# A change to a kernel

A Trainium2 kernel in raw Bass. Each change is traced through the code before it is run; then its result is given, and at the end why.

## The inputs

From the reference program:

~~~python
kernel_name = 'mk_adaln_attn_ffn_d1_seqx_r4_2db937'
~~~

The reference program's inputs, by name, type and shape:

~~~text
x: float32 [32, 64, 1024]
cond_128: float32 [32, 128]
fside_S_0: float32 [64]
L0_cond_W0: float32 [128, 128]
L0_cond_b0: float32 [128]
L0_cond_W1: float32 [128, 128]
L0_cond_b1: float32 [128]
L0_cond_W2: float32 [128, 8]
L0_cond_b2: float32 [8]
L0_cond_weight: float32 [8, 64, 64, 1]
L0_cond_bias_k: float32 [8, 64]
L0_attn_w_attn: float32 [3072, 1024]
L0_attn_w_proj: float32 [1024, 1024]
L0_attn_adapter_wte: float32 [10, 1024]
L0_attn_gating: float32 [1]
L0_cond2_weight: float32 [64, 16, 9]
L0_cond2_c_weight: float32 [64, 128]
L0_ffn_W_base: float32 [1024, 1024]
L0_ffn_b_base: float32 [1024]
L0_ffn_W_router: float32 [8, 1024]
L0_ffn_A: float32 [8, 16, 1024]
L0_ffn_B: float32 [8, 1024, 16]
~~~

## The kernel

This version passes the check below. Parts that the changes do not touch are left out, as marked.

~~~python
from contextlib import ExitStack
import numpy as np
import concourse.bass as bass
from concourse import mybir
F32 = mybir.dt.float32
F32R = mybir.dt.float32r
U32 = mybir.dt.uint32
ALU = mybir.AluOpType
ACT = mybir.ActivationFunctionType
AX = mybir.AxisListType.X
ds = bass.ds
P = 128
NB, NC, L = 32, 64, 1024
TOK = NB * NC
HD = 32
GH = P // HD
NG = L // P
UT = 512
NU = TOK // UT
UB = UT // NC
UP = UB // 2
KC = L // P
NP = NB // 2
NA = 10
NE, RANK = 8, 16
NM = 8
OB = NC * NM // P
TAPS, CG = 9, 16
PH = 8
CONV = NC // CG
NF = L + NE * RANK + NE
SCALE = 1.0 / float(np.sqrt(HD))
ASCALE = 1.0 / float(np.sqrt(L))
LORA_SCALE = 32 / RANK
HALF_SWAP = [(i + HD // 2) % HD for i in range(HD)]
Q_, K_, V_ = 0, 1, 2
MLP_COLS = (NB, P, 1, P, 1, NM, NC)
MIX_COLS = (OB * NC, OB, P // NM)
DMA_RING = 1024
def wait(eng, sem, value):
    if not isinstance(value, int) or value > 0:
        eng.wait_ge(sem, value)
def split_passes(hi_l, lo_l, hi_r, lo_r):
    return ((hi_l, hi_r), (hi_l, lo_r), (lo_l, hi_r))
class Space:
    def __init__(self, nc, prefix, at):
        self.nc, self.prefix, self.at = nc, prefix, at
    def take(self, name, shape, dt=F32):
        t = self.nc.alloc_sbuf_tensor_at(f"{self.prefix}_{name}", shape, dt, offset=self.at)
        self.at += -(-int(np.prod(shape[1:])) * 4 // 32) * 32
        return t
def split_columns(t, widths):
    ends = np.cumsum(widths)
    return [t[:, int(e - w):int(e)] for w, e in zip(widths, ends)]
def mixing(nc, ctx, d, psum, z, z_f, ctx_dram, first_weights, at):
    wst, whi, wlo, whi_f, w_in, w_hi, w_lo = first_weights
    NX = UP
    DC = 3
    bank = [psum[:, 512 * i:512 * (i + 1)] for i in range(8)]
    sb = Space(nc, "m", at).take
    def sem(name):
        return ctx.enter_context(nc.semaphore(name))
# ... lines 63 to 74 left out
    att = sb("att", [NB, NM])
# ... lines 76 to 106 left out
    NCONST = 4
    zbank = [bank[6 - 2 * j:8 - 2 * j] for j in range(NX)]
    agg_psum, aggb_psum = bank[2:4], bank[0:2]
    def turns(eng, turn, between=None):
        turn(0)
        if between:
            between()
        for it in range(1, NP // NX):
            turn(it)
# ... lines 116 to 133 left out
    def tensor(pe):
        pe.wait_ge(mlp_in, 16)
        pe.matmul(bank[0][:, 0:NB], w0, condT, start=True, stop=True).then_inc(mlp_mm, 1)
        pe.matmul(bank[1][0:NB, 2 * NB:2 * NB + NC], condT, cwT, start=True, stop=True).then_inc(ctx_mm, 1)
        pe.wait_ge(mlp_act, 1)
        pe.matmul(bank[0][:, 64:64 + NB], w1, h0[:], start=True, stop=True).then_inc(mlp_mm, 1)
        pe.wait_ge(mlp_act, 2)
        pe.wait_ge(consts, 16 * NCONST)
        pe.wait_ge(ones_set, 1)
        pe.matmul(bank[0][0:NB, 128:128 + NM], h1[:], w2, start=True, stop=False)
        pe.matmul(bank[0][0:NB, 128:128 + NM], ones[0:1, 0:NB], b2[:], start=False, stop=True).then_inc(mlp_mm, 1)
        pe.wait_ge(soft, 5)
        pe.matmul(bank[1][:, 0:NB], att_wide[:].rearrange("b o k -> b (o k)"), ident[:], start=True, stop=True
                  ).then_inc(att_turned, 1)
        pe.wait_ge(att_spread, 1)
        for n in range(OB):
# ... lines 150 to 153 left out
            if n % 2:
                mm.then_inc(agg_mm, 1)
        pe.wait_ge(bias_wide, 1)
        for n in range(OB):
            wait(pe, aggb_copied[n % 2], n // 2)
            pe.matmul(aggb_psum[n % 2][:], biask_wide[:, n, :], att_sel[:].rearrange("p b o i -> p (b o i)"),
                      start=True, stop=True).then_inc(aggb_mm, 1)
        pe.wait_ge(agg_copied, 4)
        def turn(it):
            for j in range(NX):
# ... lines 164 to 168 left out
                for c in range(KC):
                    mm = pe.matmul(zbank[j][c // 4][:, (c % 4) * P:(c % 4 + 1) * P],
                                   xbuf[j][:, c * P:(c + 1) * P],
                                   aggT[:, ds(it * NX + j, 1), :, :].rearrange("p a b o -> p (a b o)"),
                                   start=True, stop=True)
                mm.then_inc(z_mm[j], 1)
        turns(pe, turn)
    def z_place(z, it, j, part, c0, c1):
        return z[:, ds(it, 1), part, c0:c1, j * P:(j + 1) * P].rearrange("p a c t -> p (a c) t")
    def agg_copy(copy, q, b):
        return copy(aggT[NC * b:NC * (b + 1), :, b, 32 * q:32 * q + 32].rearrange("p b o -> p o b"),
                    agg_psum[q][NC * b:NC * (b + 1), :].rearrange("p (o b) -> p o b", b=NP))
    def bias_copy(copy, n):
        o = P // NM
        return copy(aggb[:].rearrange("p (i b o) -> p b o i", b=2, o=NC)[:, :, n * o:(n + 1) * o, :],
                    aggb_psum[n % 2][:].rearrange("p (b o i) -> p b o i", b=2, i=NP))
    def scalar(act):
# ... lines 186 to 188 left out
        act.wait_ge(soft, 2)
        act.activation(att[:], att[:], ACT.Exp).then_inc(soft_exp, 1)
        act.wait_ge(agg_mm, 1)
        act.wait_ge(cleared, 1)
        for b in range(2):
            agg_copy(lambda o, i: act.activation(o, i, ACT.Copy), 0, b).then_inc(agg_copied, 1)
        for n in range(1, OB, 2):
            act.wait_ge(aggb_mm, n + 1)
            bias_copy(lambda o, i: act.activation(o, i, ACT.Copy), n).then_inc(aggb_copied[1], 1)
        def split_weights():
            act.wait_ge(w_in, 16)
            for x in (K_, Q_, V_):
                act.activation(whi[:, :, x, :], wst[:, :, x, :], ACT.Copy).then_inc(w_hi[x], 1)
        def turn(it):
            for j in range(NX):
                act.wait_ge(z_sum[j], it + 1)
                act.activation(z_place(z, it, j, 0, 0, KC), zt[j][:], ACT.Copy).then_inc(z_hi[j], 1)
        turns(act, turn, split_weights)
    def z_lo(eng, it, j, c0, c1):
        return eng.tensor_tensor(z_place(z, it, j, 1, c0, c1), zt[j][:, c0:c1, :], z_place(z_f, it, j, 0, c0, c1),
                                 ALU.subtract)
    def gpsimd(pool):
        pool.memset(aggT[:], 0.0).then_inc(cleared, 1)
        def turn(it):
            for j in range(NX):
                pool.wait_ge(z_hi[j], it + 1)
                z_lo(pool, it, j, DC, KC).then_inc(z_lo_pool[j], 1)
        turns(pool, turn)
    def vector(dve):
# ... lines 218 to 221 left out
        dve.wait_ge(ctx_mm, 1)
        dve.tensor_tensor(ctx_bias[:], bank[1][0:NB, 2 * NB:2 * NB + NC], fside[:], ALU.add).then_inc(ctx_set, 1)
        dve.wait_ge(mlp_mm, 3)
        dve.reduce_max(stat[:, 0:1], bank[0][0:NB, 128:128 + NM], AX).then_inc(soft, 1)
        dve.wait_ge(soft, 1)
        dve.tensor_scalar(att[:], bank[0][0:NB, 128:128 + NM], stat[:, 0:1], None, ALU.subtract).then_inc(soft, 1)
        dve.wait_ge(soft_exp, 1)
        dve.reduce_sum(stat[:, 1:2], att[:], AX).then_inc(soft, 1)
        dve.wait_ge(soft, 3)
        dve.reciprocal(stat[:, 2:3], stat[:, 1:2]).then_inc(soft, 1)
# ... lines 232 to 249 left out
        def split_weights(names):
            for x in names:
                dve.wait_ge(w_hi[x], 1)
                dve.tensor_tensor(wlo[:, :, x, :], wst[:, :, x, :], whi_f[:, :, x, :], ALU.subtract
                                  ).then_inc(w_lo[x], 1)
        def make_lo(it, j):
            dve.wait_ge(z_hi[j], it + 1)
            z_lo(dve, it, j, 0, DC).then_inc(z_lo_dve[j], 1)
# ... lines 258 to 277 left out
def program(nc, d, psum, z, zbase, y_dram, x1_dram, ctx_dram, weights, out):
    wst, whi, wlo, whi_f, w_in, w_hi, w_lo = weights
    bank = [psum[:, 512 * i:512 * (i + 1)] for i in range(8)]
    with ExitStack() as ctx:
        def sem(name):
            return ctx.enter_context(nc.semaphore(name))
        Z = 2 * KC * UT * 4
# ... lines 285 to 305 left out
        adapters.at = max(adapters.at, front.at)
        both = Space(nc, "", adapters.at)
# ... lines 308 to 325 left out
        vbd = sb("vbd", [P, UP, 2, 2, 2 * HD])
        prob = [sb(f"prob{t}", [P, 8, NC]) for t in range(2)]
        pT = [sb(f"pT{t}", [P, UP, P]) for t in range(2)]
# ... lines 329 to 342 left out
        ysb = sb("ysb", [P, UT])
# ... lines 344 to 363 left out
        NST = 3
        wf_raw = [raw0[:], raw1[:], raw2[:]]
        PL = 5
        WF_DVE = (2, 5, 7)
        bS, bPT, bY, bAD, bQ, bK, bV = bank[0:2], bank[2], bank[3], bank[4], bank[5], bank[6], bank[7]
        AKT, AVS = 2 * P, 3 * P
        AR = GH * NA
        bF, bC, bP, bT = psum[:, 0:3 * 512], psum[:, 3 * 512:5 * 512], psum[:, 5 * 512:7 * 512], psum[:, 7 * 512:8 * 512]
        CW = 388
        cuts = [(512 * i, CW * i, min(CW * (i + 1), NF)) for i in range(3)]
        HID = 512 * 2 + L - 2 * CW
# ... lines 375 to 379 left out
        turned = {Q_: sem("a_q_turned"), K_: sem("a_k_turned")}
# ... lines 381 to 401 left out
        ainv = sem("a_ainv")
        agated = sem("a_agated")
        aprobs = sem("a_aprobs")
        a_tr = sem("a_a_tr")
        aT_copied = sem("a_aT_copied")
        akv_mm = sem("a_akv_mm")
        akv_copied = sem("a_akv_copied")
        avs_set = sem("a_avs_set")
        avh_set = sem("a_avh_set")
        aweighted = sem("a_aweighted")
        aprob_hi = sem("a_aprob_hi")
        ak_tr = sem("a_ak_tr")
        akbd_set = sem("a_akbd_set")
        avbd_set = sem("a_avbd_set")
        y_mm = sem("a_y_mm")
        y_copied = sem("a_y_copied")
        y_out = sem("a_y_out")
        NCONST, NCLEAR, NFCONST = 10, 5, 3
        fconsts = sem("f_consts")
        edges = sem("f_edges")
        wp_in = sem("f_wp_in")
        wp_hi = sem("f_wp_hi")
        wp_lo_pool = sem("f_wp_lo_pool")
        wp_lo_dve = sem("f_wp_lo_dve")
        wf_in = [sem(f"f_wf_in{i}") for i in range(NST)]
        wf_hi_set = sem("f_wf_hi")
        wf_lo_pool = sem("f_wf_lo_pool")
        wf_lo_dve = sem("f_wf_lo_dve")
        ctxb_in = sem("f_ctxb_in")
        y_in = sem("f_y_in")
        y_hi = sem("f_y_hi")
# ... lines 433 to 460 left out
            nc, ctx, d, psum, z, z[:, :, :, :, :].bitcast(F32), ctx_dram, weights, adapters_at)
        mix_sync, mix_gpsimd, mix_tensor, mix_scalar, mix_vector = parts
        def wait_z(eng, units):
            eng.wait_ge(z_lo_pool[UP - 1], units)
            eng.wait_ge(z_lo_dve[UP - 1], units)
        block = ctx.enter_context(nc.Block())
        def first(g, u):
            return isinstance(g, int) and g == 0 and u == 0
        def last(g):
            return isinstance(g, int) and g == NG - 1
        def refill(g, u):
            return u == NU - 1 and not last(g)
        def wf_lo_count(i):
            made = [k for k in range(i + 1) if (k in WF_DVE) == (i in WF_DVE)]
            return (wf_lo_dve if i in WF_DVE else wf_lo_pool), len(made)
        @block.sync
        def _(sp):
            mix_sync(sp)
            wait_z(sp, NU)
            for dst, src in ((wte, "wteT"), (cosT, "cos"), (sinT, "sin"), (mask, "mask"), (ident, "ident"),
                             (gate, "gate"), (asel, "asel"), (amask, "amask"), (afold, "afold"), (alow, "alow")):
                sp.dma_start(dst[:], d[src]).then_inc(consts, 16)
            for dst, src in ((iota, "iota"), (loraB, "loraB"), (toep, "toep")):
                sp.dma_start(dst[:], d[src]).then_inc(fconsts, 16)
            def store_y(g, u):
                sp.wait_ge(y_copied, NU * g + u + 1)
                sp.dma_start(y_dram[u * UP:(u + 1) * UP, :, ds(g, 1), :].rearrange("i p a t -> p i (a t)"),
                             ysb[:].rearrange("p (i t) -> p i t", i=UP)).then_inc(y_out, 16)
            def load_wf(i):
                if i >= NST:
                    sp.wait_ge(*wf_lo_count(i - NST))
                sp.dma_start(wf_raw[i % NST], d["wffnT"][i]).then_inc(wf_in[i % NST], 16)
            def load_y(p):
                wait(sp, y_lo, p)
                sp.dma_start(yst[:], y_dram[ds(p, 1)].rearrange("a p k t -> p (a k) t")).then_inc(y_in, 16)
            def load_x(p):
                wait(sp, x1_set, p)
                sp.dma_start(xt[:], d["x"][ds(p * 2, 2)].rearrange("b c l -> (b c) l")).then_inc(x_in, 16)
            def early(u):
                if u == 1:
                    sp.wait_ge(mm_done[V_], NU * (NG - 1) + 1)
                    for c in range(KC):
                        sp.dma_start(wp_raw[:, c, :], d["wprojT"][c]).then_inc(wp_in, 16)
                if u == NU - 1:
                    sp.wait_ge(wp_lo_pool, PL)
                    sp.wait_ge(y_out, 16 * (NU * (NG - 1) + 1))
                    load_y(0)
                    load_x(0)
                    sp.wait_ge(wp_lo_dve, KC - PL)
                    load_wf(0)
            def unit_step(g, u):
                if last(g):
                    early(u)
                if not first(g, u):
                    store_y(*((g, u - 1) if u else (g - 1, NU - 1)))
                if u == 2 and not last(g):
                    for x in (Q_, K_, V_):
                        sp.wait_ge(w_lo[x], g + 1)
                    sp.dma_start(wst[:], d["wqkvT"][ds(g + 1, 1)].rearrange("a p k x c -> p (a k) x c")
                                 ).then_inc(w_in, 16)
            def put_aside(p):
                sp.wait_ge(x1_set, p + 1)
                sp.dma_start(x1_dram[ds(p, 1)].rearrange("a t l -> (a t) l"), x1[:]).then_inc(x1_out, 16)
            def spread(p):
                sp.wait_ge(x1_out, 16 * (p + 1))
                wait(sp, conv_mm, 2 * p)
                for f in range(PH):
                    q, u = (f - TAPS // 2) % PH, int(f < TAPS // 2)
                    sp.dma_start(x8[CG * f:CG * (f + 1), :, u:u + L // PH],
                                 x1_dram[ds(p, 1)].rearrange("a (g c) (q m) -> (a c) g q m", c=CG, q=PH)[:, :, q, :]
                                 ).then_inc(x8_in, 16)
            def store_out(p):
                sp.wait_ge(out_set, p + 1)
                sp.dma_start(out[ds(p * 2, 2)].rearrange("b c l -> (b c) l"), osb[:]).then_inc(stored, 16)
            for n in range(NG * NU):
                unit_step(n // NU, n % NU)
            sp.wait_ge(scores, 2 * NG * NU)
            sp.wait_ge(ascores, NG * NU)
            for i in range(1, NST + 1):
                load_wf(i)
# ... lines 541 to 550 left out
            load_x(1)
            sp.wait_ge(y_out, 16 * NG * NU)
            sp.dma_start(bbase[:], d["bbase"]).then_inc(bbase_in, 16)
            load_y(2)
            put_aside(1)
            spread(1)
            def pair_step(p, ahead):
                if ahead >= 2:
                    load_x(p + 2)
                if ahead >= 3:
                    load_y(p + 3)
                store_out(p)
                if ahead >= 2:
                    put_aside(p + 2)
                    spread(p + 2)
# ... lines 566 to 569 left out
        def _(pool):
            mix_gpsimd(pool)
            wait_z(pool, NU)
            for t in (kbd, vbd, akbd):
                pool.memset(t[:], 0.0).then_inc(cleared, 1)
            for t in (wte2, aprob):
                pool.memset(t[:].bitcast(F32), 0.0).then_inc(cleared, 1)
            pool.wait_ge(mm_done[V_], NU * NG - 1)
            for c in range(PL):
                pool.wait_ge(wp_hi, c + 1)
                pool.tensor_tensor(wplo[:, c, :], wp_raw[:, c, :], wphi[:, c, :].bitcast(F32), ALU.subtract
                                   ).then_inc(wp_lo_pool, 1)
            for i in range(KC):
                if i not in WF_DVE:
                    pool.wait_ge(wf_hi_set, i + 1)
                    pool.tensor_tensor(wflo[:, i, :], wf_raw[i % NST], wfhi[:, i, :].bitcast(F32), ALU.subtract
                                       ).then_inc(wf_lo_pool, 1)
            pool.wait_ge(fconsts, 16 * NFCONST)
            def add_bias(p):
                pool.wait_ge(x1_set, p + 1)
                wait(pool, out_set, p)
                pool.tensor_tensor(x1b[:].rearrange("p (m q) -> p q m", q=PH), x1[:].rearrange("p (q m) -> p q m", q=PH),
                                   bbase[:].rearrange("p (m q) -> p q m", q=PH), ALU.add).then_inc(x1b_set, 1)
            def pair_step(p, ahead):
                if ahead >= 1:
                    add_bias(p + 1)
            pool.wait_ge(wf_lo_pool, KC - len(WF_DVE))
            pool.wait_ge(bbase_in, 16)
            add_bias(0)
            for p in range(NP):
                pair_step(p, min(3, NP - 1 - p))
        @block.tensor
        def _(pe):
            mix_tensor(pe)
            def attend_scores(m, groups):
                pe.wait_ge(rotated[Q_], m + 1)
                pe.wait_ge(kbd_set, m + 1)
                wait(pe, aT_copied, m)
                wait(pe, pT_copied, 2 * m)
                wait(pe, ashifted, m)
                pe.wait_ge(akbd_set, groups)
                pe.wait_ge(avs_set, groups)
                for i in range(UP):
                    for b in range(2):
                        mm = pe.matmul(bAD[NC * b:NC * (b + 1), i * GH * NA:(i + 1) * GH * NA],
                                       qr[:, (2 * i + b) * NC:(2 * i + b + 1) * NC],
                                       akbd[:].rearrange("p h a -> p (h a)"), start=True, stop=True)
                mm.then_inc(ascores, 1)
                for s in range(UP):
                    for b in range(2):
                        for t in range(2):
                            heads = slice(2 * HD * t, 2 * HD * (t + 1))
                            mm = pe.matmul(bS[t][NC * b:NC * b + NC, s * 2 * NC:(s + 1) * 2 * NC],
                                           qr[heads, (2 * s + b) * NC:(2 * s + b + 1) * NC],
                                           kbd[heads, 2 * s + b, :, :].rearrange("p h k -> p (h k)"),
                                           start=True, stop=True)
                            if s == UP - 1 and b == 1:
                                mm.then_inc(scores, 1)
            def attend_transposes(m):
                pe.wait_ge(aprobs, m + 1)
                for i in range(UP):
                    tr = pe.transpose(bS[0][:, i * P:(i + 1) * P], aprob[:, i, :].bitcast(F32),
                                      ident[:])
                tr.then_inc(a_tr, 1)
                wait(pe, pT_copied, 2 * m)
                for t, dst in ((0, bPT), (1, bS[1])):
                    pe.wait_ge(probs, 2 * m + t + 1)
                    for j in range(4):
                        tr = pe.transpose(dst[:, j * P:(j + 1) * P],
                                          prob[t][:, 2 * j:2 * j + 2, :].rearrange("p h k -> p (h k)"), ident[:])
                    tr.then_inc(p_tr, 1)
            def attend_values(m, groups):
                pe.wait_ge(aT_copied, m + 1)
                pe.wait_ge(avbd_set, groups)
                wait(pe, y_copied, m)
                pe.matmul(bY[:], avbd[:], aT[:], start=True, stop=True)
                pe.wait_ge(vbd_set, m + 1)
                pe.wait_ge(pT_copied, 2 * m + 2)
                for s in range(UP):
                    for b in range(2):
                        for hp in range(2):
                            mm = pe.matmul(bY[2 * HD * hp:2 * HD * (hp + 1), (2 * s + b) * NC:(2 * s + b + 1) * NC],
                                           vbd[:, s, b, hp, :], pT[hp][:, s, NC * b:NC * b + NC],
                                           start=False, stop=True, skip_group_check=True)
                mm.then_inc(y_mm, 1)
            def turn_adapter(g):
                pe.wait_ge(akv_copied, g + 1)
                pe.matmul(bAD[:, AVS:AVS + P], asel[:], akv[:, P:2 * P], start=True, stop=True)
                pe.matmul(bAD[:, AKT:AKT + NA], akv[:, 0:P], afold[:], start=True, stop=True).then_inc(ak_tr, 1)
            def project_qkv(x, dst, g, u):
                pe.wait_ge(w_lo[x], g + 1)
                for c in range(KC):
                    if x == V_ and u == 0 and c == KC // 2:
                        turn_adapter(g)
                    for i, (w, zs) in enumerate(split_passes(whi, wlo, z[:, u, 0, c, :], z[:, u, 1, c, :])):
                        mm = pe.matmul(dst, w[:, c, x, :], zs,
                                       start=(c == 0 and i == 0), stop=(c == KC - 1 and i == 2))
                mm.then_inc(mm_done[x], 1)
            def turn_values(m):
                pe.wait_ge(vT_copied, m + 1)
                for i in range(UP):
                    tr = pe.transpose(bV[:, i * P:(i + 1) * P], vT[:, i * P:(i + 1) * P], ident[:])
                tr.then_inc(v_tr, 1)
            def project_adapter(g, n):
                pe.wait_ge(wte_lo, 1)
                pe.wait_ge(w_lo[V_], g + 1)
                wait(pe, ashifted, n)
                for c in range(KC):
                    for i, w in enumerate((whi, wlo)):
                        mm = pe.matmul(bAD[:, 0:2 * P], wte2[:, c * 2 * NA:c * 2 * NA + P],
                                       w[:, c, K_:V_ + 1, :].rearrange("p x c -> p (x c)"),
                                       start=(c == 0 and i == 0), stop=(c == KC - 1 and i == 1))
                mm.then_inc(akv_mm, 1)
            def unit_step(g, u):
                n = NU * g + u
                groups = g + 1 if u else g
                att = not first(g, u)
                if isinstance(g, int) and g == 0:
                    wait_z(pe, u + 1 if u == 0 else NU)
                if not att:
                    for j in range(2):
                        pe.wait_ge(z_sum[j], NP // UP)
                if att:
                    attend_scores(n - 1, groups)
                    turn_values(n - 1)
                wait(pe, turned[K_], n)
                project_qkv(K_, bK, g, u)
                wait(pe, turned[Q_], n)
                project_qkv(Q_, bQ, g, u)
                if u == 0:
                    project_adapter(g, n)
                if att:
                    attend_transposes(n - 1)
                wait(pe, vbd_set, n)
                project_qkv(V_, bV, g, u)
                if att:
                    attend_values(n - 1, groups)
            def project_out(p, c0, c1):
                if c0 == 0:
                    pe.wait_ge(y_lo, p + 1)
                    wait(pe, x1_set, p)
                for c in range(c0, c1):
                    for i, (y, w) in enumerate(split_passes(yhi, ylo, wphi, wplo)):
                        for n in range(2):
                            mm = pe.matmul(bP[:, n * 512:(n + 1) * 512], y[:, c, :], w[:, c, n * 512:(n + 1) * 512],
                                           start=(c == 0 and i == 0), stop=(c == KC - 1 and i == 2))
                if c1 == KC:
                    mm.then_inc(proj_mm, 1)
            def convolve(p):
                pe.wait_ge(x8_in, 16 * PH * (p + 1))
                wait(pe, conv_set, 2 * p)
                for b in range(2):
                    for g in range(CONV):
                        for j in range(2):
                            o = 512 * b + P * g
                            mm = pe.matmul(bC[:, o:o + P], x8[:, CONV * b + g, j:j + P], toep[:, g, j, :],
                                           start=(j == 0), stop=(j == 1))
                    mm.then_inc(conv_mm, 1)
            def last_layer(p, columns, c):
                if isinstance(p, int) and p == 0:
# ... lines 730 to 732 left out
                for i, (a, w) in enumerate(split_passes(chi, clo, wfhi, wflo)):
                    for k in columns:
                        if c == 0 and i == 0:
                            wait(pe, bank_free[k], p)
                        at, n0, n1 = cuts[k]
                        mm = pe.matmul(bF[:, at:at + n1 - n0], a[:, c, :], w[:, c, n0:n1],
                                       start=(c == 0 and i == 0), stop=(c == KC - 1 and i == 2))
                        if c == KC - 1 and i == 2 and k == 2:
                            mm.then_inc(hidden_mm, 1)
                        if c == KC - 1 and i == 2 and k == 1:
                            mm.then_inc(ffn_mm, 1)
            def turn_hidden(p):
                pe.wait_ge(hw_set, p + 1)
                wait(pe, hwT_set, p)
                pe.transpose(bT[:, 0:P], hw[:], ident[:]).then_inc(hw_tr, 1)
            def low_rank(p):
                if isinstance(p, int) and p == 0:
                    pe.wait_ge(lora_lo, 1)
                pe.wait_ge(hwT_set, p + 1)
                for k in (2, 0, 1):
                    at, n0, n1 = cuts[k]
                    n1 = min(n1, L)
                    for h, w in split_passes(hwThi, hwTlo, loraBhi, loraBlo):
                        mm = pe.matmul(bF[:, at:at + n1 - n0], h[:], w[:, n0:n1],
                                       start=False, stop=True, skip_group_check=True)
                    if k != 0:
                        mm.then_inc(lora_mm, 1)
            for n in range(NG * NU):
                unit_step(n // NU, n % NU)
            m = NG * NU - 1
            attend_scores(m, NG)
            turn_values(m)
            pe.wait_ge(turned[Q_], NG * NU)
            pe.wait_ge(turned[K_], NG * NU)
            pe.wait_ge(wp_lo_pool, PL)
            pe.wait_ge(wp_lo_dve, KC - PL)
            project_out(0, 0, KC)
            attend_transposes(m)
            attend_values(m, NG)
            project_out(1, 0, 6)
            pe.wait_ge(fconsts, 16 * NFCONST)
            pe.wait_ge(y_copied, NG * NU)
            pe.wait_ge(ashifted, NG * NU)
            pe.wait_ge(edges, 2)
            convolve(0)
            project_out(1, 6, KC)
            def pair_step(p, ahead):
                if ahead >= 2:
                    for c in range(KC):
                        last_layer(p, (2, 0, 1), c)
# ... lines 783 to 787 left out
                    project_out(p + 2, 5, KC)
                    return
                for k in (2, 0, 1):
                    if k == 1:
# ... lines 792 to 797 left out
            for p in range(NP):
                pair_step(p, min(3, NP - 1 - p))
        @block.scalar
        def _(act):
            mix_scalar(act)
            act.wait_ge(consts, 16 * NCONST)
            act.wait_ge(cleared, NCLEAR)
            act.activation(wte2_parts[:, :, 0, :], wte[:], ACT.Copy).then_inc(wte_hi, 1)
            def split_hi(x, g, n):
                act.wait_ge(w_in, 16 * g + 16)
                wait(act, mm_done[x], n)
                if x != Q_:
                    wait(act, akv_mm, g)
                act.activation(whi[:, :, x, :], wst[:, :, x, :], ACT.Copy).then_inc(w_hi[x], 1)
            def attend_exp(m):
                for t in range(2):
                    act.wait_ge(shifted, 2 * m + t + 1)
                    act.activation(prob[t][:], prob[t][:], ACT.Exp, scale=SCALE).then_inc(exped, 1)
                act.wait_ge(ashifted, m + 1)
                act.activation(atmp[:], atmp[:], ACT.Exp, scale=ASCALE).then_inc(aexped, 1)
            def attend_copies(m):
                act.wait_ge(a_tr, m + 1)
                wait(act, y_mm, m)
                act.activation(aT[:], bS[0][:], ACT.Copy).then_inc(aT_copied, 1)
                for t, src in ((0, bPT), (1, bS[1])):
                    act.wait_ge(p_tr, 2 * m + t + 1)
                    act.activation(pT[t][:].rearrange("p s q -> p (s q)"), src[:], ACT.Copy).then_inc(pT_copied, 1)
            def y_copy(m):
                act.wait_ge(y_mm, m + 1)
                wait(act, y_out, 16 * m)
                act.activation(ysb[:], bY[:], ACT.Copy).then_inc(y_copied, 1)
            def wproj_hi(c0, c1):
                for c in range(c0, c1):
                    act.wait_ge(mm_done[V_], NU * (NG - 1) + 2)
                    act.wait_ge(wp_in, 16 * KC)
                    act.activation(wphi[:, c, :], wp_raw[:, c, :], ACT.Copy).then_inc(wp_hi, 1)
            def wffn_hi(i0, i1):
                for i in range(i0, i1):
                    act.wait_ge(mm_done[V_], NU * NG)
                    act.wait_ge(wf_in[i % NST], 16 * (i // NST + 1))
                    act.activation(wfhi[:, i, :], wf_raw[i % NST], ACT.Copy).then_inc(wf_hi_set, 1)
            def split_y(p):
                act.wait_ge(y_in, 16 * (p + 1))
                wait(act, proj_mm, p)
                act.activation(yhi[:], yst[:], ACT.Copy).then_inc(y_hi, 1)
            def split_conv(p):
                wait(act, ffn_mm, p)
                for b in range(2):
                    act.wait_ge(conv_set, 2 * p + b + 1)
                    act.activation(chi[:, :, NC * b:NC * (b + 1)], ct[:, :, NC * b:NC * (b + 1)], ACT.Copy
                                   ).then_inc(c_hi, 1)
            def route_and_copy(p):
                act.wait_ge(route, ROUTE_EXP + ROUTE_ALL * p)
                act.activation(rs[:, 1:2], rs[:, 0:1], ACT.Exp).then_inc(route_exp, 1)
                act.wait_ge(hw_tr, p + 1)
                wait(act, lora_mm, 2 * p)
                act.activation(hwThi[:], bT[:, 0:P], ACT.Copy).then_inc(hwT_hi, 1)
            def unit_step(g, u):
                n = NU * g + u
                att = not first(g, u)
                if att:
                    attend_exp(n - 1)
                act.wait_ge(rotated[K_], n + 1)
                wait(act, scores, 2 * n)
                for h in range(GH):
                    cp = act.activation(kbd[HD * h:HD * (h + 1), :, h % 2, :],
                                        kr[HD * h:HD * (h + 1), :].rearrange("p (b k) -> p b k", k=NC), ACT.Copy)
                cp.then_inc(kbd_set, 1)
                if refill(g, u):
                    split_hi(K_, g + 1, n + 1)
                if u == 0:
                    act.wait_ge(akv_mm, g + 1)
                    wait(act, ak_tr, g)
                    act.activation(akv[:], bAD[0:2 * NA, 0:2 * P], ACT.Copy).then_inc(akv_copied, 1)
                if att:
                    attend_copies(n - 1)
                if last(g) and u == 2:
                    wproj_hi(0, 4)
                if last(g) and u == NU - 1:
                    split_y(0)
                if refill(g, u):
                    split_hi(Q_, g + 1, n + 1)
                if u == 0:
                    act.wait_ge(ak_tr, g + 1)
                    wait(act, ascores, n)
                    for h in range(GH):
                        cp = act.activation(akbd[HD * h:HD * (h + 1), h, :], bAD[HD * h:HD * (h + 1), AKT:AKT + NA],
                                            ACT.Copy)
                    cp.then_inc(akbd_set, 1)
                act.wait_ge(mm_done[V_], n + 1)
                wait(act, v_tr, n)
                act.activation(vT[:], bV[:], ACT.Copy).then_inc(vT_copied, 1)
                if refill(g, u):
                    split_hi(V_, g + 1, n + 1)
                if att:
                    y_copy(n - 1)
                act.wait_ge(v_tr, n + 1)
                wait(act, y_mm, n)
                for b in range(2):
                    for h in range(2):
                        cp = act.activation(
                            vbd[NC * h:NC * (h + 1), :, b, :, HD * h:HD * (h + 1)],
                            bV[NC * b:NC * (b + 1), :].rearrange("p (s a h e) -> p s a h e", s=UP, a=2, h=2)[:, :, :, h, :],
                            ACT.Copy)
                cp.then_inc(vbd_set, 1)
                if last(g) and u == 2:
                    wproj_hi(4, KC)
            for n in range(NG * NU):
                unit_step(n // NU, n % NU)
            wffn_hi(0, 1)
            m = NG * NU - 1
            attend_exp(m)
            wffn_hi(1, 4)
            attend_copies(m)
            split_y(1)
            y_copy(m)
            wffn_hi(4, KC - 1)
            act.wait_ge(y_out, 16 * NG * NU)
            act.wait_ge(fconsts, 16 * NFCONST)
            act.activation(loraBhi[:], loraB[:], ACT.Copy).then_inc(lora_hi, 1)
            wffn_hi(KC - 1, KC)
            split_conv(0)
            def pair_step(p, ahead):
                if ahead >= 2:
                    split_y(p + 2)
                route_and_copy(p)
                if ahead >= 1:
                    split_conv(p + 1)
            for p in range(NP):
                pair_step(p, min(3, NP - 1 - p))
        @block.vector
        def _(dve):
# ... lines 930 to 936 left out
            def split_lo(x, g, n):
                dve.wait_ge(w_hi[x], g + 1)
                wait(dve, mm_done[x], n)
                if x != Q_:
                    wait(dve, akv_mm, g)
                dve.tensor_tensor(wlo[:, :, x, :], wst[:, :, x, :], whi_f[:, :, x, :], ALU.subtract
                                  ).then_inc(w_lo[x], 1)
            def rotate(x, src, dst, n, used, count):
                tab = [t[:].rearrange("p (a k) -> p a k", a=1).broadcast_to([P, UB, NC]) for t in (cosT, sinT)]
                i = 0 if x == K_ else 2
                dve.wait_ge(mm_done[x], n + 1)
                wait(dve, rotated[Q_ if x == K_ else K_], n if x == K_ else n + 1)
                for s, c in used:
                    wait(dve, s, c)
                dve.tensor_tensor(dst[:].rearrange("p (b k) -> p b k", k=NC),
                                  src[:].rearrange("p (b k) -> p b k", k=NC), tab[0], ALU.mult).then_inc(rot_step, 1)
                dve.stream_shuffle(rot[:], src[:], HALF_SWAP).then_inc(turned[x], 1)
                dve.wait_ge(turned[x], n + 1)
                r = rot[:].rearrange("p (b k) -> p b k", k=NC)
                dve.tensor_tensor(r, r, tab[1], ALU.mult).then_inc(rot_step, 1)
                dve.wait_ge(rot_step, 4 * n + i + 2)
                dve.tensor_tensor(dst[:], dst[:], rot[:], ALU.add).then_inc(rotated[x], 1)
            def attend_softmax(m):
                maskb = mask[:].rearrange("p (a k) -> p a k", a=1).broadcast_to([P, 8, NC])
                def spread(t, k):
                    return stat[:, t, k, :].rearrange("p (a b) -> p a b", b=1).broadcast_to([P, 8, NC])
                def aspread(k):
                    return astat[:, k, :].rearrange("p (a b) -> p a b", b=1).broadcast_to([P, UP * GH, NA])
                for t in range(2):
                    dve.wait_ge(scores, 2 * m + t + 1)
                    wait(dve, p_tr, 2 * m)
                    dve.tensor_tensor(prob[t][:], bS[t][:].rearrange("p (a k) -> p a k", k=NC), maskb, ALU.add
                                      ).then_inc(masked, 1)
                    dve.wait_ge(masked, 2 * m + t + 1)
                    dve.tensor_reduce(stat[:, t, 0, :], prob[t][:], AX, ALU.max).then_inc(row_max, 1)
                    dve.wait_ge(row_max, 2 * m + t + 1)
                    dve.tensor_tensor(prob[t][:], prob[t][:], spread(t, 0), ALU.subtract).then_inc(shifted, 1)
                dve.wait_ge(ascores, m + 1)
                asrc = bAD[:, 0:UP * GH * NA].rearrange("p (a k) -> p a k", k=NA)
                dve.tensor_reduce(astat[:, 0, :], asrc, AX, ALU.max).then_inc(amax, 1)
                dve.wait_ge(amax, m + 1)
                wait(dve, aprobs, m)
                dve.tensor_tensor(atmp[:], asrc, aspread(0), ALU.subtract).then_inc(ashifted, 1)
                for t in range(2):
                    dve.wait_ge(exped, 2 * m + t + 1)
                    dve.tensor_reduce(stat[:, t, 1, :], prob[t][:], AX, ALU.add).then_inc(row_sum, 1)
                    dve.wait_ge(row_sum, 2 * m + t + 1)
                    dve.reciprocal(stat[:, t, 2, :], stat[:, t, 1, :]).then_inc(inverted, 1)
                    dve.wait_ge(inverted, 2 * m + t + 1)
                    dve.tensor_tensor(prob[t][:], prob[t][:], spread(t, 2), ALU.mult).then_inc(probs, 1)
                dve.wait_ge(aexped, m + 1)
                dve.tensor_reduce(astat[:, 1, :], atmp[:], AX, ALU.add).then_inc(asum, 1)
                dve.wait_ge(asum, m + 1)
                dve.reciprocal(astat[:, 2, :], astat[:, 1, :]).then_inc(ainv, 1)
                dve.wait_ge(ainv, m + 1)
                dve.tensor_scalar(astat[:, 2, :], astat[:, 2, :], gate[:, 0:1], None, ALU.mult).then_inc(agated, 1)
                dve.wait_ge(agated, m + 1)
                wait(dve, a_tr, m)
                dve.tensor_tensor(atmp[:], atmp[:], aspread(2), ALU.mult).then_inc(aweighted, 1)
                dve.wait_ge(aweighted, m + 1)
                parts = aprob[:, :, 0:3 * AR].rearrange("p i (c k) -> p i c k", c=3)
                flat = atmp[:].rearrange("p (i h) a -> p i (h a)", i=UP)
                dve.tensor_copy(parts[:, :, 0:3:2, :],
                                flat.rearrange("p i (c k) -> p i c k", c=1).broadcast_to([P, UP, 2, AR])
                                ).then_inc(aprob_hi, 1)
                dve.wait_ge(aprob_hi, m + 1)
                dve.tensor_tensor(aprob[:, :, AR:2 * AR], flat, aprob[:, :, 0:AR].bitcast(F32), ALU.subtract
                                  ).then_inc(aprobs, 1)
            def wproj_lo(c0, c1):
                for c in range(c0, c1):
                    dve.wait_ge(mm_done[V_], NU * NG - 1)
                    dve.wait_ge(wp_hi, c + 1)
                    dve.tensor_tensor(wplo[:, c, :], wp_raw[:, c, :], wphi[:, c, :].bitcast(F32), ALU.subtract
                                      ).then_inc(wp_lo_dve, 1)
            def wffn_lo(i):
                dve.wait_ge(wf_hi_set, i + 1)
                dve.tensor_tensor(wflo[:, i, :], wf_raw[i % NST], wfhi[:, i, :].bitcast(F32), ALU.subtract
                                  ).then_inc(wf_lo_dve, 1)
            def split_y(p):
                dve.wait_ge(y_hi, p + 1)
                wait(dve, proj_mm, p)
                dve.tensor_tensor(ylo[:], yst[:], yhi[:].bitcast(F32), ALU.subtract).then_inc(y_lo, 1)
            def residual(p):
                dve.wait_ge(proj_mm, p + 1)
                dve.wait_ge(x_in, 16 * (p + 1))
                wait(dve, x1b_set, p)
                wait(dve, x1_out, 16 * p)
                dve.tensor_tensor(x1[:].rearrange("p (q m) -> p m q", q=PH), bP.rearrange("p (m q) -> p m q", q=PH),
                                  xt[:].rearrange("p (m q) -> p m q", q=PH), ALU.add).then_inc(x1_set, 1)
            def convolved(p):
                wait(dve, c_lo, 2 * p)
                wait(dve, ffn_mm, p)
                for b in range(2):
                    tokens = slice(NC * b, NC * (b + 1))
                    dve.wait_ge(conv_mm, 2 * p + b + 1)
                    dve.tensor_tensor(
                        ct[:, :, tokens].rearrange("p q (g o) -> p g q o", g=CONV),
                        bC[:, 512 * b:512 * (b + 1)].rearrange("p (g q o) -> p g q o", g=CONV, q=PH),
                        ctxb[:, ds(p * P + b * NC, NC)].rearrange("p (g a o) -> p g a o", g=CONV, a=1)
                        .broadcast_to([P, CONV, PH, CG]), ALU.add).then_inc(conv_set, 1)
                    dve.wait_ge(c_hi, 2 * p + b + 1)
                    dve.tensor_tensor(clo[:, :, tokens], ct[:, :, tokens], chi[:, :, tokens].bitcast(F32), ALU.subtract
                                      ).then_inc(c_lo, 1)
            def router(p):
                base = ROUTE_ALL * p
                count = [0]
                def then(ins):
                    ins.then_inc(route, 1)
                    count[0] += 1
                    dve.wait_ge(route, base + count[0])
# ... lines 1047 to 1055 left out
                dve.wait_ge(route_exp, p + 1)
                then(dve.tensor_scalar(rs[:, 2:3], rs[:, 1:2], 1.0, None, ALU.add))
                then(dve.reciprocal(rs[:, 3:4], rs[:, 2:3]))
                then(dve.tensor_scalar(rs[:, 6:7], rs[:, 3:4], LORA_SCALE, None, ALU.mult))
                then(dve.tensor_tensor(rs[:, 7:8], rs[:, 1:2], rs[:, 6:7], ALU.mult))
                for k in range(2):
                    then(dve.tensor_scalar(we[:, k, :], iota[:], rs[:, 4 + k:5 + k], rs[:, 6 + k:7 + k],
                                           ALU.is_equal, ALU.mult))
                then(dve.tensor_tensor(we[:, 2, :], we[:, 0, :], we[:, 1, :], ALU.add))
                assert count[0] == ROUTE_ALL
                wait(dve, hw_tr, p)
# ... lines 1067 to 1069 left out
                                  ALU.mult).then_inc(hw_set, 1)
                dve.wait_ge(hwT_hi, p + 1)
                wait(dve, lora_mm, 2 * p)
                dve.tensor_tensor(hwTlo[:], bT[:, 0:P], hwThi[:].bitcast(F32), ALU.subtract).then_inc(hwT_set, 1)
            def finish(p):
                dve.wait_ge(lora_mm, 2 * p + 1)
                dve.wait_ge(x1b_set, p + 1)
                wait(dve, stored, 16 * p)
                dve.tensor_tensor(osb[:, 2 * CW:L], bF[:, 1024:HID], x1b[:, 2 * CW:L], ALU.add).then_inc(hidden_free, 1)
                dve.wait_ge(lora_mm, 2 * p + 2)
                dve.tensor_tensor(osb[:, 0:2 * CW].rearrange("p (a c) -> p a c", a=2),
                                  bF[:, 0:1024].rearrange("p (a c) -> p a c", a=2)[:, :, 0:CW],
                                  x1b[:, 0:2 * CW].rearrange("p (a c) -> p a c", a=2), ALU.add).then_inc(out_set, 1)
            def unit_step(g, u):
                n = NU * g + u
                if not first(g, u):
                    attend_softmax(n - 1)
                rotate(K_, bK, kr, n, ((kbd_set, n),), n)
                if last(g) and u == NU - 1:
                    wproj_lo(PL, KC - 1)
                rotate(Q_, bQ, qr, n, ((scores, 2 * n), (ascores, n)), n)
                if refill(g, u):
                    split_lo(K_, g + 1, n + 1)
                    split_lo(Q_, g + 1, n + 1)
                    split_lo(V_, g + 1, n + 1)
                if u == 0:
                    dve.wait_ge(akbd_set, g + 1)
                    wait(dve, avbd_set, g)
                    dve.tensor_tensor(avs[:], bAD[:, AVS:AVS + P], amask[:], ALU.mult).then_inc(avs_set, 1)
                    dve.wait_ge(avs_set, g + 1)
                    dve.tensor_scalar(avh[:], avs[:], alow[:, 0:1], None, ALU.mult).then_inc(avh_set, 1)
                    dve.wait_ge(avh_set, g + 1)
                    wait(dve, y_mm, n)
                    dve.tensor_tensor(avbd[:], avs[:], avh[:].bitcast(F32), ALU.subtract).then_inc(avbd_set, 1)
                if last(g) and u == NU - 1:
                    wproj_lo(KC - 1, KC)
                    split_y(0)
            for n in range(NG * NU):
                unit_step(n // NU, n % NU)
            attend_softmax(NG * NU - 1)
            wffn_lo(WF_DVE[0])
            residual(0)
            split_y(1)
            wffn_lo(WF_DVE[1])
            dve.wait_ge(fconsts, 16 * NFCONST)
            dve.wait_ge(ctxb_in, 16)
            dve.wait_ge(wp_lo_dve, KC - PL)
            convolved(0)
            wffn_lo(WF_DVE[2])
            residual(1)
            dve.wait_ge(y_out, 16 * NG * NU)
            dve.wait_ge(lora_hi, 1)
            dve.tensor_tensor(loraBlo[:], loraB[:], loraBhi[:].bitcast(F32), ALU.subtract).then_inc(lora_lo, 1)
            def pair_step(p, ahead):
                if ahead >= 2:
                    split_y(p + 2)
                router(p)
                if ahead >= 2:
                    finish(p)
                if ahead >= 1:
                    convolved(p + 1)
                if ahead < 2:
                    finish(p)
                if ahead >= 2:
                    residual(p + 2)
            for p in range(NP):
                pair_step(p, min(3, NP - 1 - p))
ROUTE_EXP, ROUTE_ALL = 3, 12
def build(nc, d, out):
    y_dram = nc.dram_tensor("y_scratch", (NP, P, NG, P), F32).ap()
    ctx_dram = nc.dram_tensor("ctx_scratch", (1, TOK), F32).ap()
    x1_dram = nc.dram_tensor("x1_scratch", (NP, P, L), F32).ap()
    with ExitStack() as ctx:
        psum = ctx.enter_context(nc.psum_tensor("psum", [P, 8 * 512], F32))
        zbase = -(-nc.sbuf_base // 32) * 32
        z = ctx.enter_context(nc.sbuf_tensor("z", [P, NU, 2, KC, UT], F32R))
        wst = ctx.enter_context(nc.sbuf_tensor("w_st", [P, KC, 3, P], F32))
        whi = ctx.enter_context(nc.sbuf_tensor("w_hi", [P, KC, 3, P], F32R))
        wlo = ctx.enter_context(nc.sbuf_tensor("w_lo", [P, KC, 3, P], F32R))
        w_in = ctx.enter_context(nc.semaphore("w_in"))
        w_his = {x: ctx.enter_context(nc.semaphore(f"w_hi_set{x}")) for x in (Q_, K_, V_)}
        w_los = {x: ctx.enter_context(nc.semaphore(f"w_lo_set{x}")) for x in (Q_, K_, V_)}
        weights = (wst, whi, wlo, whi[:, :, :, :].bitcast(F32), w_in, w_his, w_los)
        program(nc, d, psum, z, zbase, y_dram, x1_dram, ctx_dram, weights, out)
def constants():
# ... lines 1155 to 1160 left out
    return {
        "asel": ((row[None, :] % NA == np.arange(2 * NA)[:, None] % NA) & (part < 3)[None, :]).astype(np.float32),
        "afold": np.tile(np.eye(NA, dtype=np.float32), (2, 1)),
        "alow": (part == 2)[:, None].astype(np.float32),
        "amask": ((row[:, None] // NA == np.arange(P)[None, :] // HD) & (part < 3)[:, None]).astype(np.float32),
        "cos": np.tile(np.concatenate([cos, cos], 0), (GH, 1)),
        "sin": np.tile(np.concatenate([-sin, sin], 0), (GH, 1)),
        "mask": np.where(k <= q, 0.0, -1e30).astype(np.float32),
        "ident": np.eye(P, dtype=np.float32),
        "iota": np.tile(np.arange(NE, dtype=np.float32), (P, 1)),
# ... lines 1171 to 1201 left out
def kernel(**inputs):
# ... lines 1203 to 1206 left out
    for name, a in {**layouts({k: np.asarray(a) for k, a in inputs.items()}), **constants()}.items():
        a = np.ascontiguousarray(a)
        arrays[f"in_{name}"] = a
        d[name] = nc.dram_tensor(f"in_{name}", a.shape, mybir.dt.from_np(a.dtype), kind="ExternalInput").ap()
    out = nc.dram_tensor("out_0", (NB, NC, L), F32, kind="ExternalOutput").ap()
# ... lines 1212 to 1215 left out
~~~

## The check

Each version is built for the chip and then run in the instruction-level simulator with its race detector on. The run must end, and the outputs must be finite and agree with the reference within bounds. A version can fail by a data race, a semaphore race, a deadlock, NaN or inf, wrong values, a read of memory that it has not written, or a refusal by the build. The simulator fills memory that was never written with NaN and refuses most reads of bytes that still belong to an earlier tile.

## Change 1, to the kernel above

~~~diff
--- before.py
+++ after.py
@@ -645,13 +645,17 @@
                 pe.matmul(bY[:], avbd[:], aT[:], start=True, stop=True)
                 pe.wait_ge(vbd_set, m + 1)
                 pe.wait_ge(pT_copied, 2 * m + 2)
+                pe.wait_ge(turned[K_], min(m + 2, NG * NU))
                 for s in range(UP):
                     for b in range(2):
                         for hp in range(2):
-                            mm = pe.matmul(bY[2 * HD * hp:2 * HD * (hp + 1), (2 * s + b) * NC:(2 * s + b + 1) * NC],
-                                           vbd[:, s, b, hp, :], pT[hp][:, s, NC * b:NC * b + NC],
-                                           start=False, stop=True, skip_group_check=True)
-                mm.then_inc(y_mm, 1)
+                            for h, dst in enumerate((bY, bK)):
+                                rows = slice(NC * h, NC * (h + 1))
+                                mm = pe.matmul(dst[2 * HD * hp:2 * HD * (hp + 1), (2 * s + b) * NC:(2 * s + b + 1) * NC],
+                                               vbd[rows, s, b, hp, :], pT[hp][rows, s, NC * b:NC * b + NC],
+                                               start=(h == 1), stop=True, skip_group_check=True)
+                                if s == UP - 1 and b == 1 and hp == 1:
+                                    mm.then_inc(y_mm, 1)
             def turn_adapter(g):
                 pe.wait_ge(akv_copied, g + 1)
                 pe.matmul(bAD[:, AVS:AVS + P], asel[:], akv[:, P:2 * P], start=True, stop=True)
@@ -693,6 +697,7 @@
                     attend_scores(n - 1, groups)
                     turn_values(n - 1)
                 wait(pe, turned[K_], n)
+                wait(pe, y_copied, n - 1)
                 project_qkv(K_, bK, g, u)
                 wait(pe, turned[Q_], n)
                 project_qkv(Q_, bQ, g, u)
@@ -817,15 +822,11 @@
                 act.activation(atmp[:], atmp[:], ACT.Exp, scale=ASCALE).then_inc(aexped, 1)
             def attend_copies(m):
                 act.wait_ge(a_tr, m + 1)
-                wait(act, y_mm, m)
+                wait(act, y_mm, 2 * m)
                 act.activation(aT[:], bS[0][:], ACT.Copy).then_inc(aT_copied, 1)
                 for t, src in ((0, bPT), (1, bS[1])):
                     act.wait_ge(p_tr, 2 * m + t + 1)
                     act.activation(pT[t][:].rearrange("p s q -> p (s q)"), src[:], ACT.Copy).then_inc(pT_copied, 1)
-            def y_copy(m):
-                act.wait_ge(y_mm, m + 1)
-                wait(act, y_out, 16 * m)
-                act.activation(ysb[:], bY[:], ACT.Copy).then_inc(y_copied, 1)
             def wproj_hi(c0, c1):
                 for c in range(c0, c1):
                     act.wait_ge(mm_done[V_], NU * (NG - 1) + 2)
@@ -889,10 +890,8 @@
                 act.activation(vT[:], bV[:], ACT.Copy).then_inc(vT_copied, 1)
                 if refill(g, u):
                     split_hi(V_, g + 1, n + 1)
-                if att:
-                    y_copy(n - 1)
                 act.wait_ge(v_tr, n + 1)
-                wait(act, y_mm, n)
+                wait(act, y_mm, 2 * n)
                 for b in range(2):
                     for h in range(2):
                         cp = act.activation(
@@ -910,7 +909,6 @@
             wffn_hi(1, 4)
             attend_copies(m)
             split_y(1)
-            y_copy(m)
             wffn_hi(4, KC - 1)
             act.wait_ge(y_out, 16 * NG * NU)
             act.wait_ge(fconsts, 16 * NFCONST)
@@ -1002,6 +1000,10 @@
                 dve.wait_ge(aprob_hi, m + 1)
                 dve.tensor_tensor(aprob[:, :, AR:2 * AR], flat, aprob[:, :, 0:AR].bitcast(F32), ALU.subtract
                                   ).then_inc(aprobs, 1)
+            def add_heads(m):
+                dve.wait_ge(y_mm, 2 * m + 2)
+                wait(dve, y_out, 16 * m)
+                dve.tensor_tensor(ysb[:], bY[:], bK[:], ALU.add).then_inc(y_copied, 1)
             def wproj_lo(c0, c1):
                 for c in range(c0, c1):
                     dve.wait_ge(mm_done[V_], NU * NG - 1)
@@ -1082,6 +1084,8 @@
                                   x1b[:, 0:2 * CW].rearrange("p (a c) -> p a c", a=2), ALU.add).then_inc(out_set, 1)
             def unit_step(g, u):
                 n = NU * g + u
+                if n >= 2:
+                    add_heads(n - 2)
                 if not first(g, u):
                     attend_softmax(n - 1)
                 rotate(K_, bK, kr, n, ((kbd_set, n),), n)
@@ -1099,16 +1103,18 @@
                     dve.wait_ge(avs_set, g + 1)
                     dve.tensor_scalar(avh[:], avs[:], alow[:, 0:1], None, ALU.mult).then_inc(avh_set, 1)
                     dve.wait_ge(avh_set, g + 1)
-                    wait(dve, y_mm, n)
+                    wait(dve, y_mm, 2 * n)
                     dve.tensor_tensor(avbd[:], avs[:], avh[:].bitcast(F32), ALU.subtract).then_inc(avbd_set, 1)
                 if last(g) and u == NU - 1:
                     wproj_lo(KC - 1, KC)
                     split_y(0)
             for n in range(NG * NU):
                 unit_step(n // NU, n % NU)
+            add_heads(NG * NU - 2)
             attend_softmax(NG * NU - 1)
             wffn_lo(WF_DVE[0])
             residual(0)
+            add_heads(NG * NU - 1)
             split_y(1)
             wffn_lo(WF_DVE[1])
             dve.wait_ge(fconsts, 16 * NFCONST)
~~~

### Trace

1. The diff, hunk by hunk.
- `attend_values`: adds `pe.wait_ge(turned[K_], min(m + 2, NG * NU))`. Each value matmul splits into two 64-row halves: h=0 adds into bY (bank 3) and h=1 goes with start=True into bK (bank 6). `y_mm` rises by 2 per unit.
- PE `unit_step`: adds `wait(pe, y_copied, n - 1)` before K projects into bK.
- Scalar: `y_copy` and its three uses go away. Two `y_mm` waits become `2 * m` and `2 * n`.
- Vector: new `add_heads(m)` sums bY and bK into ysb and increments `y_copied`. It is called at the start of unit n for n-2, after the loop for 30, and after `residual(0)` for 31. The avbd wait becomes `2 * n`.

2. Sizes: NU = 2048/512 = 4, NG = 8, so 32 units; UP = 4. Banks come from `bS, bPT, bY, bAD, bQ, bK, bV = bank[0:2], bank[2], ... bank[7]`, so bY is 3, bQ is 5, bK is 6 and bV is 7.

3. Is the arithmetic of the split right? The vbd copies fill rows NC*h..NC*(h+1) with columns HD*h..HD*(h+1) of each head pair, and the rest is the memset zero. Rows 0:64 and rows 64:128 are therefore two addends of the old 128-row product. The bY half adds onto the adapter matmul, which ran with start=True over all 128 partitions. The bK half covers 4 × 2 column blocks of 64 (512 columns) and two partition halves, so the whole bank is written. Each start=True clears bits but not data over the bank and the written quadrants (the Trainium skill, PSUM page), and no bK block is added to a second time, so earlier blocks survive. Numerically the two banks sum correctly.

4. Do the row tiles collide in a bank? h=0 writes only bank 3 and h=1 only bank 6, so the two row tiles never share a bank in this loop.

5. `y_mm` counts: `mm.then_inc` fires for s=3, b=1, hp=1 at both h, giving 2 per unit. For m=0, `add_heads` waits for 2; for m=31 it waits for 64. The vbd wait in unit n is 2n, meaning values n-1 are done; aT and avbd match. All printed waits agree.

6. Deadlock in unit 0 and unit 1? In unit 0, `y_copied` is waited at -1, which `wait` skips. In unit 1, values(0) waits for `turned[K_]` >= 2, given by `rotate(K_)` of DVE unit 1. That rotation needs `mm_done[K_]` 2, and PE projects K earlier in the same unit. No cycle appears.

7. Middle trip, n=15 (g=3, u=3). DVE starts with `add_heads(13)`, which needs `y_mm` 28 from values(13) in PE unit 14. That needs `turned[K_]` 15 from DVE unit 14, `pT_copied` from ACT unit 14 and `y_copied` 13 from DVE unit 14. All lie behind. SP in unit 14 does `store_y` of 13, needing `y_copied` 14, which the start of DVE unit 15 gives. Only then is wst loaded for group 4, and ACT's `split_hi(K_, ...)` waits for it in unit 15. DVE reaches its `split_lo` waits later than `add_heads(13)`, so this chain closes as well.

8. ysb reuse: `wait(dve, y_out, 16 * m)` precedes the write, and SP stores only after `y_copied`. The one-in-flight rule for `y_out` remains. At unit 31 SP wants 16*29; the store of 29 can only follow `add_heads(29)`, which itself waited for 16*29, so increments do not mix.

9. bK reuse inside the loop: K projection n waits for `y_copied` n-1, meaning `add_heads(n-2)` has read bank 6. Values n-1 overwrite bank 6 after `turned[K_]` n+1, the shuffle of K n; the earlier rotate product from src sits ahead of it on the same DVE FIFO, and its completion is covered by the later shuffle's increment as with the projection. The in-loop protocol holds.

10. Operand legality of `dve.tensor_tensor(ysb[:], bY[:], bK[:], ALU.add)`. Both tensor inputs are PSUM. The Trainium skill (PSUM page) states a VectorE instruction may take at most one tensor input from PSUM, and given two the second is read as zeros with no error. On the chip the bK half, the odd heads of each pair, would be lost. Whether the builder refuses it or the simulator models it, the skill does not say. This is a real fault giving wrong values or a refusal.

11. Who else uses bank 6 after the loop? `bP` is `psum[:, 5 * 512:7 * 512]`, so banks 5 and 6; `project_out` writes `bP[:, n * 512:(n + 1) * 512]`, and n=1 is bank 6, bK itself. In the old code bK was dead once `turned[K_]` reached 32; now it holds value results.

12. PE tail: values(30) at the end of unit 31 writes bK. Then `attend_scores(31)`, `turn_values(31)`, waits on `turned` 32, `wp_lo_pool` 5 and `wp_lo_dve` 3, then `project_out(0, 0, KC)`, which waits for `y_lo` 1. DVE tail: unit 31 ends with `wproj_lo(KC - 1, KC)` and `split_y(0)`, and only after that comes `add_heads(30)`. `y_lo` 1, `wp_lo_pool` 5, `wp_lo_dve` 3 and `turned` 32, which PE waited on, are all reached before `add_heads(30)`. Does `attend_scores(31)` help? It waits for `ashifted` 31, `aT_copied` 31, `pT_copied` 62 and `rotated[Q_]` 32, all given before `add_heads(30)`. None is `y_copied` 31. So `project_out(0)` writes bank 6 while `add_heads(30)` reads it, with no ordering.

13. Second overlap: after `project_out(0)`, `attend_values(31)` rewrites bank 6. Its waits are `aT_copied` 32, `avbd_set` 8, `y_copied` 31, `vbd_set` 32, `pT_copied` 64 and `turned[K_]` 32. `residual(0)` reads bP on DVE after `attend_softmax(31)` and `wffn_lo`. The `pT_copied` wait needs the softmax, and nothing there waits for `x1_set` 1. The projection of pair 0 in columns 512..1023 can be overwritten before or during that read.

14. `project_out(1, 0, 6)` waits for `y_lo` 2, produced by `split_y(1)` after `add_heads(31)`, and for `x1_set` 1. That place is safe.

15. Weighing: the bank 6 accesses of steps 12 and 13 are unordered in printed lines on every schedule, and the race detector should report them. The two-PSUM-input add comes earlier in the program, but by the skill it raises no error and would show only in the final comparison, unless the build refuses it. Forecast: a data race on bank 6 between PE and VectorE at the tail of the attention phase, with refusal by the build as the next likeliest outcome.

Verdict before the run: it fails with a data race (chance of passing: 4 in 100).

### Result

The version was refused by the build.

~~~text
AssertionError: tensor_tensor: in0 and in1 cannot both be in PSUM; an instruction reads at most one non-scalar input from PSUM (copy one to SBUF first)
  line 926, in program: @block.vector
  line 1112, in _: unit_step(n // NU, n % NU)
  line 1088, in unit_step: add_heads(n - 2)
  line 1006, in add_heads: dve.tensor_tensor(ysb[:], bY[:], bK[:], ALU.add).then_inc(y_copied, 1)
~~~

## Trying a fix

Step 10 found this: the message names `tensor_tensor` in `add_heads`, with in0 `bY` and in1 `bK` both in PSUM. A repair can pass one half through SBUF; `ysb` already serves. Steps 12 and 13 name the hidden bank 6 overlaps, mended together with it.

~~~diff
--- before.py
+++ after.py
@@ -416,4 +416,5 @@
         y_mm = sem("a_y_mm")
         y_copied = sem("a_y_copied")
+        y_half = sem("a_y_half")
         y_out = sem("a_y_out")
         NCONST, NCLEAR, NFCONST = 10, 5, 3
@@ -650,5 +651,5 @@
                     for b in range(2):
                         for hp in range(2):
-                            for h, dst in enumerate((bY, bK)):
+                            for h, dst in enumerate((bY, bV if m == NG * NU - 1 else bK)):
                                 rows = slice(NC * h, NC * (h + 1))
                                 mm = pe.matmul(dst[2 * HD * hp:2 * HD * (hp + 1), (2 * s + b) * NC:(2 * s + b + 1) * NC],
@@ -772,4 +773,5 @@
             pe.wait_ge(wp_lo_pool, PL)
             pe.wait_ge(wp_lo_dve, KC - PL)
+            pe.wait_ge(y_copied, NG * NU - 1)
             project_out(0, 0, KC)
             attend_transposes(m)
@@ -910,4 +912,5 @@
             attend_copies(m)
             split_y(1)
+            act.wait_ge(y_mm, 2 * NG * NU)
             wffn_hi(4, KC - 1)
             act.wait_ge(y_out, 16 * NG * NU)
@@ -1004,5 +1007,8 @@
                 dve.wait_ge(y_mm, 2 * m + 2)
                 wait(dve, y_out, 16 * m)
-                dve.tensor_tensor(ysb[:], bY[:], bK[:], ALU.add).then_inc(y_copied, 1)
+                dve.tensor_copy(ysb[:], bY[:]).then_inc(y_half, 1)
+                dve.wait_ge(y_half, m + 1)
+                odd = bV if m == NG * NU - 1 else bK
+                dve.tensor_tensor(ysb[:], ysb[:], odd[:], ALU.add).then_inc(y_copied, 1)
             def wproj_lo(c0, c1):
                 for c in range(c0, c1):
~~~

Each add now has one PSUM input, and `y_half` orders its read of `ysb`. `project_out(0, 0, KC)` follows `add_heads(30)`; unit 31 uses bank 7, free after `vbd_set` 32 and held until `y_copied` 32. The scalar wait restores an order lost with `y_copy`. The new waits form no cycle in printed lines. Left-out aliases, one more semaphore and row-tile handling remain risks, but a pass is likelier. Chance of passing: 77 in 100.

The patched version passed the check.

The pass confirms that copying `bY` into `ysb` before the add cures the fault, and that the three tail edits fit with it; the patched version was not run on a chip. No edit was tested alone. `act.wait_ge(y_mm, 2 * NG * NU)` guards a possible alias in left-out lines, a guess, so it may be surplus. ScalarE could make the `bY` copy instead.

## Why change 1 failed

The rule is the one that step 10 takes from the Trainium skill's PSUM page: a VectorE instruction takes at most one tensor input from PSUM. Different banks do not help, because the limit is on the memory. Before the change, `y_copy` on ScalarE read `bY` alone and wrote `ysb` in SBUF, so these lines had one PSUM input.

On a chip. The build refuses this version, so no program exists and nothing reaches a chip.

The trace in hindsight. Step 10 found the real cause and quoted the line. It left open whether the build refuses it.

Step 15 went wrong in the ranking. It put the bank 6 race first because the add "raises no error and would show only in the final comparison", and so gave too little weight to a build-time check of a static operand rule. Both operands are printed as slices of `psum`, and a refusal by the build precedes any race detector. A breach certain at `add_heads(0)`, which unit 2 emits, outranks a race after unit 31.

The second fault, in steps 12 and 13, follows from the printed lines, but no run showed it. The patched version does not have it. `pe.wait_ge(y_copied, NG * NU - 1)` orders the read of bank 6 for unit 30 before `project_out(0, 0, KC)`. For unit 31 the second half goes to `bV`, so the last value matmuls no longer write into `bP`.

Step 1 miscounts one thing: the diff removes the definition of `y_copy` and two calls, `y_copy(n - 1)` and `y_copy(m)`, not three uses. Nothing later rests on that. The counts of step 5 hold: `y_mm` ends at 64.

To carry over. When a change gives a VectorE instruction two tensor inputs, check the memory of both first: at most one may lie in PSUM, even when they lie in different banks (the PSUM page exempts the inputs of the `MATCH_VALUE_LOAD` pairs). A `[P, 1]` pointer scalar does not count. Rank an operand breach that the build can see above a race, since the build comes before the run.
